# A change to a kernel

A Trainium2 kernel in raw Bass. Each change is traced through the code before it is run; then its result is given, and at the end why.

## The inputs

From the reference program:

~~~python
kernel_name = 'mk_perceiver_d1_seqx_r8_3b9205'
~~~

The reference program's inputs, by name, type and shape:

~~~text
x: float32 [32, 64, 512]
ctx_4096: float32 [32, 128, 512]
L0_xattn_Wq_d: float32 [512, 64]
L0_xattn_W_qk: float32 [64, 512]
L0_xattn_Wkv_d: float32 [512, 32]
L0_xattn_Wv_u: float32 [32, 512]
L0_attn_Wqkv: float32 [512, 384]
L0_attn_bqkv: float32 [384]
L0_attn_Wo: float32 [128, 512]
L0_attn_bo: float32 [512]
L0_ffn_weight: float32 [512, 512]
L0_ffn_hadamard: float32 [512, 512]
~~~

## The kernel

This version passes the check below. Parts that the changes do not touch are left out, as marked.

~~~python
from contextlib import ExitStack
import numpy as np
import concourse.bass as bass
from concourse import mybir
F32 = mybir.dt.float32
BF16 = mybir.dt.bfloat16
ALU = mybir.AluOpType
ACT = mybir.ActivationFunctionType
AX = mybir.AxisListType
P = 128
B, SQ, SKV, E = 32, 64, 128, 512
PAIRS = B // 2
EC = E // P
NH, LAT = 16, 32
LQ = E // 8
D2 = E // 4
EPS = 1e-5
ROUND = 1.5 * 2.0 ** 23
QMAX, QMIN, FLOOR = 7.0, -8.0, 1e-5
LOOP = (2, 6)
def perceiver_kernel(nc, x_rows, x_cols, ctx_cols, wq_d, w_qk, wkv_d, wv_u, wqkv, bqkv, wo, bo, weight, hadamard, out):
    with ExitStack() as ctx:
        def sb(name, shape, dt=F32):
            return ctx.enter_context(nc.sbuf_tensor(name, shape, dt))
        def sem(name):
            return ctx.enter_context(nc.semaphore(name))
# ... lines 27 to 31 left out
        wqkv_s = sb("wqkv_s", [P, EC, 3 * D2])
# ... lines 33 to 35 left out
        bv_wide = sb("bv_wide", [P, P])
        const_row = sb("const_row", [P, E])
        had_s = sb("had_s", [P, EC, E])
        w_rows = sb("w_rows", [P, EC, E])
        w_neg = sb("w_neg", [P, E])
        tern = sb("tern", [P, EC, E], BF16)
        tern_t = sb("tern_t", [P, EC, E], BF16)
# ... lines 43 to 47 left out
        scale_row = sb("scale_row", [P, E])
        ident = sb("ident", [P, P])
        ident_b = sb("ident_b", [P, P], BF16)
        fold = sb("fold", [P, LAT])
        fold4 = sb("fold4", [P, 4, LAT])
        mean_w = sb("mean_w", [P, P])
# ... lines 54 to 61 left out
        lat = sb("lat", [P, P + 2 * SKV])
# ... lines 63 to 79 left out
        x2t = sb("x2t", [P, EC, P])
        q2 = sb("q2", [P, P])
        k2 = sb("k2", [P, P])
# ... lines 83 to 90 left out
        x3 = sb("x3", [P, 2, E])
# ... lines 92 to 100 left out
        qscale = sb("qscale", [P, 1])
        z = sb("z", [P, E])
        qi = sb("qi", [P, E], BF16)
        qi_t = sb("qi_t", [P, EC, P], BF16)
        prod = sb("prod", [P, E])
        res = sb("res", [P, 2, E])
        ps = ctx.enter_context(nc.psum_tensor("ps", [P, 8, 512], F32))
        B1, B2, B3, B4 = 4, 5, 6, 7
        qit_bank = ps[:, B4, :].bitcast(BF16)[:, 0:E]
        ld_w = {k: sem("ld_" + k) for k in ("wq", "wkv", "wqk", "wv", "wqkv", "b", "wo", "w", "had")}
        ld_xt = [sem(f"ld_xt{i}") for i in range(2)]
        ld_ct = [sem(f"ld_ct{i}") for i in range(2)]
        ld_xr = [sem(f"ld_xr{i}") for i in range(2)]
        res_free = [sem(f"res_free{i}") for i in range(2)]
        (consts_set, ident_set, zero_wv, mean_made, wq_ready, wabs_done, wscale_done, whalf_done, neg_done,
         tern_done, ternt_made, ternt_read, fold_made, wide_done, row_made, row_read, cb_made, const_ready, bvw_done,
         hmean_made, had_ready) = [sem(n) for n in (
            "consts_set", "ident_set", "zero_wv", "mean_made", "wq_ready", "wabs_done", "wscale_done", "whalf_done",
            "neg_done", "tern_done", "ternt_made", "ternt_read", "fold_made", "wide_done", "row_made", "row_read",
            "cb_made", "const_ready", "bvw_done", "hmean_made", "had_ready")]
        made = {k: sem("made_" + k) for k in (
            "lat", "qt", "ckv", "s", "pt", "u", "xo", "x2t", "qk", "v", "s2", "p2t", "o2t", "wo", "x3t", "had", "qit", "int")}
        read = {k: sem("read_" + k) for k in (
            "lat", "qt", "ckv", "pt", "u", "xo", "x2t", "qk", "v", "p2t", "o2t", "wo", "x3t", "had", "qit", "int")}
        done = {k: sem("done_" + k) for k in (
            "stat1", "mv1", "aux1", "qk_scale", "mx", "nmx", "exp", "sum", "rsum", "xm", "stat2", "mv2", "aux2", "rstd2",
            "x2n", "x2b", "mx2", "nmx2", "exp2", "rsum2", "stat3", "mv3", "aux3", "rstd3", "floor3", "amax", "step", "qinv",
            "qi", "qscale", "res")}
        def after(eng, s, pair, per=1):
            if isinstance(pair, int) and pair < 0:
                return
            eng.wait_ge(s, (pair + 1) * per)
        def pipeline(body):
            def at(i):
                body(i, i // 2, i % 2, 0 <= i + 1 < PAIRS, 0 <= i < PAIRS, 0 <= i - 1 < PAIRS, 0 <= i - 2 < PAIRS)
            for i in range(-1, 2 * LOOP[0]):
                at(i)
            return at
        def looped(eng, body):
            at = pipeline(body)
            with eng.Fori(*LOOP) as j:
                body(j * 2, j, 0, True, True, True, True)
                body(j * 2 + 1, j, 1, True, True, True, True)
            for i in range(2 * LOOP[1], PAIRS + 2):
                at(i)
        block = ctx.enter_context(nc.Block())
        @block.sync
        def _(sp):
            def load_cols(pair, par):
                after(sp, made["lat"], pair - 2)
                sp.dma_start(xt[:, par], x_cols[bass.ds(pair, 1)].rearrange("o p c t -> (o p) c t")).then_inc(ld_xt[par], 16)
                sp.dma_start(ct[:, par], ctx_cols[bass.ds(pair, 1)].rearrange("o p c t -> (o p) c t")).then_inc(ld_ct[par], 16)
            def load_rows(pair, par):
                after(sp, read["xo"], pair - 2)
                sp.dma_start(xr[:, par], x_rows[bass.ds(pair, 1)].rearrange("o p e -> (o p) e")).then_inc(ld_xr[par], 16)
            def store(pair, par):
                after(sp, done["res"], pair)
                sp.dma_start(out[bass.ds(pair, 1)].rearrange("o p e -> (o p) e"), res[:, par]).then_inc(res_free[par], 16)
            sp.dma_start(wq_raw[:], wq_d.rearrange("(c p) n -> p c n", p=P)).then_inc(ld_w["wq"], 16)
            sp.dma_start(wkv_s[:], wkv_d.rearrange("(c p) n -> p c n", p=P)).then_inc(ld_w["wkv"], 16)
            load_cols(0, 0)
            for r in range(2):
                sp.dma_start(wqk2[64 * r:64 * r + 64, :], w_qk).then_inc(ld_w["wqk"], 16)
            load_rows(0, 0)
            load_cols(1, 1)
            for s in range(3):
                sp.dma_start(b_qkv[:, s:s + 1], bqkv.rearrange("(s p o) -> s p o", p=P, o=1)[s]).then_inc(ld_w["b"], 16)
            sp.dma_start(bo_row[:], bo.rearrange("(o n) -> o n", o=1).to_broadcast([P, E])).then_inc(ld_w["b"], 16)
            sp.dma_start(w_rows[:], weight.rearrange("(c p) n -> p c n", p=P)).then_inc(ld_w["w"], 16)
            sp.dma_start(wo_s[:], wo).then_inc(ld_w["wo"], 16)
            sp.wait_ge(zero_wv, 1)
            for r in range(4):
                sp.dma_start(wv_bd[32 * r:32 * r + 32, :, 32 * r:32 * r + 32],
                             wv_u.rearrange("l (c r d) -> l c r d", c=EC, r=4)[:, :, r, :]).then_inc(ld_w["wv"], 16)
            load_rows(1, 1)
            sp.dma_start(had_s[:], hadamard.rearrange("(c p) n -> p c n", p=P)).then_inc(ld_w["had"], 16)
            sp.dma_start(wqkv_s[:], wqkv.rearrange("(c p) n -> p c n", p=P)).then_inc(ld_w["wqkv"], 16)
            load_cols(2, 0)
            def body(i, k, par, front, cross, self_, quant):
                pre = isinstance(i, int)
                if not pre or 3 <= i < PAIRS + 3:
                    store(i - 3, 1 - par)
                if not pre or 0 <= i < PAIRS - 3:
                    load_cols(i + 3, 1 - par)
                if not pre or 1 <= i < PAIRS - 1:
                    load_rows(i + 1, 1 - par)
            looped(sp, body)
            store(PAIRS - 1, (PAIRS - 1) % 2)
            for par in range(2):
                sp.wait_ge(res_free[par], 16 * (1 + PAIRS // 2))
        @block.gpsimd
        def _(pool):
            nc.gpsimd.memset(mean_w[:], 1.0 / E).then_inc(consts_set, 1)
            nc.gpsimd.memset(power[:], -0.5).then_inc(consts_set, 1)
            nc.gpsimd.memset(ident[:], 0.0).then_inc(ident_set, 1)
            nc.gpsimd.memset(ident_b[:], 0.0).then_inc(ident_set, 1)
            nc.gpsimd.memset(p2[:], 0.0).then_inc(consts_set, 1)
            pool.wait_ge(ident_set, 2)
            for m in (ident, ident_b):
                nc.gpsimd.affine_select(out=m[:], in_=m[:], compare_op=ALU.not_equal, fill=1.0, base=0,
                                        pattern=[[-1, P]], channel_multiplier=1).then_inc(ident_set, 1)
            nc.gpsimd.memset(wv_bd[:], 0.0).then_inc(zero_wv, 1)
            pool.wait_ge(consts_set, 3)
            for par in range(2):
                nc.gpsimd.memset(res[:, par, 0:1], 0.0).then_inc(res_free[par], 16)
            def body(i, k, par, front, cross, self_, quant):
                if self_:
                    after(pool, done["aux2"], i - 1)
                    after(pool, done["x2n"], i - 2)
                    after(pool, made["x2t"], i - 2)
                    nc.gpsimd.tensor_tensor(rstd2[:], aux2[:, 0:1], power[:], ALU.pow).then_inc(done["rstd2"], 1)
                    pool.wait_ge(consts_set, 3)
                    after(pool, done["rstd2"], i - 1)
                    nc.gpsimd.tensor_scalar(x2n[:], x2[:], aux2[:, 1:2], rstd2[:], ALU.add, ALU.mult)\
                        .then_inc(done["x2n"], 1)
                if quant:
                    after(pool, done["aux3"], i - 2)
                    after(pool, done["step"], i - 3)
                    nc.gpsimd.tensor_tensor(rstd3[:], aux3[:], power[:], ALU.pow).then_inc(done["rstd3"], 1)
                    pool.wait_ge(consts_set, 3)
                    after(pool, done["rstd3"], i - 2)
                    nc.gpsimd.tensor_scalar(floor3[:], aux3[:], rstd3[:], FLOOR, ALU.mult, ALU.mult)\
                        .then_inc(done["floor3"], 1)
                if self_:
                    if isinstance(i, int) and i == 1:
                        pool.wait_ge(const_ready, 1)
                    after(pool, read["wo"], i - 2)
                    nc.gpsimd.tensor_tensor(x2b[:], x2[:], const_row[:], ALU.add).then_inc(done["x2b"], 1)
                if front:
                    after(pool, done["aux1"], i + 1)
                    nc.gpsimd.tensor_tensor(qk_scale[:], aux1[:], power[:], ALU.pow).then_inc(done["qk_scale"], 1)
                if quant:
                    after(pool, read["int"], i - 2)
                    pool.wait_ge(res_free[par], k * 16)
                    nc.gpsimd.tensor_tensor(res[:, par], prod[:], x3[:, par], ALU.add).then_inc(done["res"], 1)
            looped(pool, body)
        @block.scalar
        def _(act):
            def copy(dst, src):
                return nc.scalar.activation(dst, src, ACT.Copy)
            def body(i, k, par, front, cross, self_, quant):
                def exps(h0, h1):
                    for h in range(h0, h1):
                        last = nc.scalar.activation(prob[:, h, :], ps[:, h // 4, (h % 4) * P:(h % 4) * P + P], ACT.Exp,
                                                    bias=nmx[:, h:h + 1], scale=qk_scale[:])
                    return last
                def pt_copy(r):
                    after(act, made["pt"], i * 4 + r)
                    copy(prob_t[:, r, :, :], ps[:, r, :].rearrange("p (c t) -> p c t", c=EC)).then_inc(read["pt"], 1)
                if cross:
                    after(act, done["nmx"], i * 2)
                    exps(0, 4)
                if quant:
                    after(act, made["x3t"], i - 2)
                    after(act, made["had"], i - 3)
                    copy(x3t[:], ps[:, B2, :].rearrange("p (c t) -> p c t", c=EC)).then_inc(read["x3t"], 1)
                if cross:
                    exps(4, 8).then_inc(done["exp"], 1)
                if front:
                    after(act, made["lat"], i + 1)
                    copy(lat[:], ps[:, B3, 0:P + 2 * SKV]).then_inc(read["lat"], 1)
                if cross:
                    after(act, done["nmx"], i * 2 + 1)
                    exps(8, 12)
                if self_:
                    after(act, made["x2t"], i - 1)
                    copy(x2t[:], ps[:, B2, :].rearrange("p (c t) -> p c t", c=EC)).then_inc(read["x2t"], 1)
                if cross:
                    exps(12, 16).then_inc(done["exp"], 1)
                    if isinstance(i, int) and i == 1:
                        act.wait_ge(ternt_made, 1)
                        copy(tern_t[:, 0:2, :], ps[:, B4, :].bitcast(BF16).rearrange("p (c o) -> p c o", c=2))\
                            .then_inc(ternt_read, 1)
                    pt_copy(0)
                    pt_copy(1)
                if self_:
                    after(act, made["qk"], i - 1)
                    if isinstance(i, int) and i == 1:
                        act.wait_ge(ld_w["b"], 64)
                    nc.scalar.activation(q2[:], ps[:, B1, 0:P], ACT.Identity, bias=b_qkv[:, 0:1])
                    nc.scalar.activation(k2[:], ps[:, B1, P:2 * P], ACT.Identity, bias=b_qkv[:, 1:2])\
                        .then_inc(read["qk"], 1)
                    after(act, made["v"], i - 1)
                    copy(v2[:], ps[:, B2, 0:P]).then_inc(read["v"], 1)
                if cross:
                    pt_copy(2)
                    pt_copy(3)
                if front:
                    after(act, made["qt"], i + 1)
                    copy(q_t[:], ps[:, B2, :].rearrange("p (c b q) -> p b c q", c=EC, b=2)).then_inc(read["qt"], 1)
                if self_:
                    after(act, done["nmx2"], i - 1)
# ... lines 293 to 297 left out
                if front:
                    after(act, made["ckv"], i + 1)
                    copy(ckv[:, 1 - par], ps[:, B1, 0:2 * SKV + 2 * LAT]).then_inc(read["ckv"], 1)
                if self_:
                    after(act, made["p2t"], i - 1)
                    copy(p2t[:], ps[:, B3, 0:P]).then_inc(read["p2t"], 1)
                if isinstance(i, int) and i == 0:
                    act.wait_ge(row_made, 1)
                    copy(scale_row[:], ps[:, B4, :]).then_inc(row_read, 1)
                if isinstance(i, int) and i == 1:
                    act.wait_ge(ternt_made, 2)
                    copy(tern_t[:, 2:4, :], ps[:, B4, :].bitcast(BF16).rearrange("p (c o) -> p c o", c=2))\
                        .then_inc(ternt_read, 1)
                if cross:
                    after(act, made["u"], i)
                    after(act, made["xo"], i - 1)
                    copy(u_t[:], ps[:, B2, :].rearrange("p (c t) -> p c t", c=EC)).then_inc(read["u"], 1)
                if self_:
                    after(act, made["o2t"], i - 1)
                    after(act, made["wo"], i - 2)
                    copy(o2t[:], ps[:, B3, 0:P]).then_inc(read["o2t"], 1)
            looped(act, body)
        @block.vector
        def _(dve):
            V = nc.vector
            dve.wait_ge(mean_made, 1)
            dve.wait_ge(ld_w["wq"], 16)
            V.tensor_tensor(wq_c[:], wq_raw[:], ps[:, B4, 0:LQ].unsqueeze(1).to_broadcast([P, EC, LQ]),
                            ALU.subtract).then_inc(wq_ready, 1)
            dve.wait_ge(ident_set, 4)
            V.tensor_reduce(fold[:], ident[:].rearrange("p (r l) -> p l r", r=4), AX.X, ALU.add).then_inc(fold_made, 1)
            dve.wait_ge(fold_made, 1)
            V.tensor_copy(fold4[:], fold[:].unsqueeze(1).to_broadcast([P, 4, LAT])).then_inc(fold_made, 1)
            def ternary():
                dve.wait_ge(ld_w["w"], 16)
                V.tensor_reduce(w_abs[:], w_rows[:], AX.X, ALU.add, apply_absolute_value=True).then_inc(wabs_done, 1)
                dve.wait_ge(wabs_done, 1)
                V.tensor_scalar(w_scale[:], w_abs[:], 1.0 / E, FLOOR, ALU.mult, ALU.max).then_inc(wscale_done, 1)
                dve.wait_ge(wscale_done, 1)
                V.tensor_scalar(w_half[:], w_scale[:], 0.5, None, ALU.mult)
                V.tensor_scalar(w_nhalf[:], w_scale[:], -0.5, None, ALU.mult).then_inc(whalf_done, 1)
                V.tensor_copy(w_wide[:], w_scale[:].unsqueeze(2).to_broadcast([P, EC, P])).then_inc(wide_done, 1)
                dve.wait_ge(whalf_done, 1)
                for c in range(EC):
# ... lines 342 to 347 left out
            def body(i, k, par, front, cross, self_, quant):
                def largest(pair, half):
                    h = slice(8 * half, 8 * half + 8)
                    V.tensor_reduce(mx[:, h], ps[:, 2 * half:2 * half + 2, :].rearrange("p r (c k) -> p (r c) k", c=EC),
                                    AX.X, ALU.max).then_inc(done["mx"], 1)
                    after(dve, done["qk_scale"], pair)
                    dve.wait_ge(done["mx"], pair * 2 + 1 + half)
                    V.tensor_scalar(nmx[:, h], mx[:, h], qk_scale[:], -1.0, ALU.mult, ALU.mult).then_inc(done["nmx"], 1)
                def sums(half):
                    h = slice(8 * half, 8 * half + 8)
                    dve.wait_ge(done["exp"], i * 2 + 1 + half)
                    V.tensor_reduce(sum_a[:, h], prob[:, h, :], AX.X, ALU.add).then_inc(done["sum"], 1)
# ... lines 360 to 386 left out
                if quant:
# ... lines 388 to 393 left out
                    after(dve, done["floor3"], i - 3)
                    V.tensor_scalar(aux3[:], mv3[:, 1:2], EPS, None, ALU.add).then_inc(done["aux3"], 1)
                    after(dve, made["had"], i - 2)
                    V.tensor_reduce(amax[:], ps[:, B4, :], AX.X, ALU.max, apply_absolute_value=True)\
# ... lines 398 to 405 left out
                    after(dve, done["qinv"], i - 2)
                    V.tensor_scalar(z[:], ps[:, B4, :], qinv[:], ROUND, ALU.mult, ALU.add).then_inc(read["had"], 1)
                    after(dve, read["had"], i - 2)
                    V.tensor_scalar(qi[:], z[:], ROUND, QMAX, ALU.subtract, ALU.min).then_inc(done["qi"], 1)
                if cross:
                    after(dve, done["rsum"], i - 1)
                    sums(0)
                    sums(1)
                if quant:
                    after(dve, made["qit"], i - 2)
                    V.tensor_scalar(qi_t[:], qit_bank.rearrange("p (c t) -> p c t", c=EC), QMIN, None, ALU.max)\
                        .then_inc(read["qit"], 1)
                if isinstance(i, int) and i == 1:
                    dve.wait_ge(hmean_made, 1)
                    V.tensor_tensor(had_s[:], had_s[:], ps[:, B4, :].unsqueeze(1).to_broadcast([P, EC, E]), ALU.subtract)\
                        .then_inc(had_ready, 1)
                if front:
                    dve.wait_ge(ld_xr[1 - par], (k + par + 1) * 16)
                    after(dve, made["lat"], i + 1)
                    V.bn_stats(stat1[:], xr[:, 1 - par]).then_inc(done["stat1"], 1)
                    dve.wait_ge(ld_w["wq"], 16)
                    after(dve, done["stat1"], i + 1)
                    V.bn_aggr(mv1[:], stat1[:]).then_inc(done["mv1"], 1)
                    after(dve, done["mv1"], i + 1)
                    after(dve, done["qk_scale"], i)
                    V.tensor_scalar(aux1[:], mv1[:, 1:2], EPS, float(LAT), ALU.add, ALU.mult).then_inc(done["aux1"], 1)
                if self_:
                    after(dve, made["s2"], i - 1)
                    V.tensor_reduce(mx2[:], ps[:, B3, 0:SQ], AX.X, ALU.max).then_inc(done["mx2"], 1)
                    after(dve, done["mx2"], i - 1)
                    V.tensor_scalar(nmx2[:], mx2[:], -float(D2) ** -0.5, None, ALU.mult).then_inc(done["nmx2"], 1)
                if cross:
                    after(dve, done["sum"], i, 2)
# ... lines 439 to 444 left out
                if quant:
                    after(dve, read["int"], i - 3)
                    V.tensor_scalar(qscale[:], step_raw[:], rstd3[:], None, ALU.mult).then_inc(done["qscale"], 1)
                    after(dve, made["int"], i - 2)
                    after(dve, done["qscale"], i - 2)
                    after(dve, done["res"], i - 3)
                    if isinstance(i, int) and i == 2:
                        dve.wait_ge(row_read, 1)
                    V.scalar_tensor_tensor(prod[:], ps[:, B4, :], qscale[:], scale_row[:], ALU.mult, ALU.mult)\
                        .then_inc(read["int"], 1)
                if front:
                    after(dve, made["s"], i + 1)
                    largest(i + 1, 0)
# ... lines 458 to 464 left out
            looped(dve, body)
        @block.tensor
        def _(pe):
            pe.wait_ge(consts_set, 3)
            pe.wait_ge(ld_w["wq"], 16)
            for c in range(EC):
                mm = pe.matmul(ps[:, B4, 0:LQ], mean_w[:], wq_raw[:, c, :], start=(c == 0), stop=(c == EC - 1))
            mm.then_inc(mean_made, 1)
            pe.wait_ge(ident_set, 4)
            pe.wait_ge(wq_ready, 1)
            def wide_bias():
                pe.wait_ge(bvw_done, 1)
                pe.wait_ge(ld_w["wo"], 16)
                pe.matmul(ps[:, B4, :], bv_wide[:], wo_s[:], start=True, stop=True).then_inc(cb_made, 1)
            def wide_scale():
                pe.wait_ge(wide_done, 1)
                pe.wait_ge(const_ready, 1)
                for o in range(EC):
                    mm = pe.matmul(ps[:, B4, o * P:(o + 1) * P], w_wide[:, o, :], ident[:], start=True, stop=True)
                mm.then_inc(row_made, 1)
            def hadamard_mean():
                pe.wait_ge(ld_w["had"], 16)
                pe.wait_ge(row_read, 1)
                for c in range(EC):
                    mm = pe.matmul(ps[:, B4, :], mean_w[:], had_s[:, c, :], start=(c == 0), stop=(c == EC - 1))
                mm.then_inc(hmean_made, 1)
            def ternary_transposed(half):
                if half == 0:
                    pe.wait_ge(tern_done, EC)
                    pe.wait_ge(had_ready, 1)
                else:
                    pe.wait_ge(ternt_read, 1)
                for c in range(2):
                    for o in range(EC):
                        col = (EC * c + o) * P
                        mm = pe.transpose(ps[:, B4, :].bitcast(BF16)[:, col:col + P],
                                          tern[:, o, (2 * half + c) * P:(2 * half + c + 1) * P], ident_b[:])
                mm.then_inc(ternt_made, 1)
            def body(i, k, par, front, cross, self_, quant):
                first = isinstance(i, int)
                def transposed(r):
                    if r % 2 == 0:
                        pe.wait_ge(done["exp"], i * 2 + r // 2 + 1)
                    for c in range(EC):
                        mm = pe.transpose(ps[:, r, c * P:(c + 1) * P], prob[:, 4 * r + c, :], ident[:])
                    mm.then_inc(made["pt"], 1)
                if self_:
                    after(pe, read["u"], i - 1)
                    if first and i == 1:
                        pe.wait_ge(ld_w["wv"], 64)
                    for c in range(EC):
                        mm = pe.matmul(ps[:, B1, c * P:(c + 1) * P], u_t[:, c, :], wv_bd[:, c, :], start=True, stop=True)
                    mm.then_inc(made["xo"], 1)
                if quant:
                    after(pe, read["wo"], i - 2)
                    for c in range(EC):
                        mm = pe.transpose(ps[:, B2, c * P:(c + 1) * P], x3[:, par, c * P:(c + 1) * P], ident[:])
                    mm.then_inc(made["x3t"], 1)
                if front:
                    pe.wait_ge(ld_xt[1 - par], (k + par + 1) * 16)
                    for h in range(2):
                        for t in range(2):
                            c = 2 * t + h
# ... lines 528 to 530 left out
                    if first and i == -1:
                        pe.wait_ge(ld_w["wkv"], 16)
                    for c in range(EC):
                        mm = pe.matmul(ps[32 * c:32 * c + 32, B3, P:P + 2 * SKV], wkv_s[:, c, :], ct[:, 1 - par, c, :],
                                       start=True, stop=True)
                    mm.then_inc(made["lat"], 1)
                if first and i == 0:
                    wide_bias()
                if first and i == 1:
                    hadamard_mean()
                if quant:
                    after(pe, read["x3t"], i - 2)
                    after(pe, read["int"], i - 3)
                    if first and i == 2:
                        pe.wait_ge(ternt_read, 2)
                    for c in range(EC):
                        mm = pe.matmul(ps[:, B4, :], x3t[:, c, :], had_s[:, c, :], start=(c == 0), stop=(c == EC - 1))
                    mm.then_inc(made["had"], 1)
                if self_:
                    after(pe, done["x2n"], i - 1)
                    for c in range(EC):
                        mm = pe.transpose(ps[:, B2, c * P:(c + 1) * P], x2n[:, c * P:(c + 1) * P], ident[:])
                    mm.then_inc(made["x2t"], 1)
                if cross:
                    transposed(0)
                    transposed(1)
                if self_:
                    after(pe, read["x2t"], i - 1)
                    if first and i == 1:
                        pe.wait_ge(ld_w["wqkv"], 16)
                    for s in range(2):
                        for c in range(EC):
                            mm = pe.matmul(ps[:, B1, s * P:(s + 1) * P], wqkv_s[:, c, s * P:(s + 1) * P], x2t[:, c, :],
                                           start=(c == 0), stop=(c == EC - 1))
                    mm.then_inc(made["qk"], 1)
                    for c in range(EC):
                        mm = pe.matmul(ps[:, B2, 0:P], x2t[:, c, :], wqkv_s[:, c, 2 * P:3 * P],
                                       start=(c == 0), stop=(c == EC - 1))
                    mm.then_inc(made["v"], 1)
                if first and i == 1:
                    ternary_transposed(0)
                if quant:
                    after(pe, done["qi"], i - 2)
                    for c in range(EC):
                        mm = pe.transpose(qit_bank[:, c * P:(c + 1) * P], qi[:, c * P:(c + 1) * P], ident_b[:])
                    mm.then_inc(made["qit"], 1)
                if cross:
                    transposed(2)
                    transposed(3)
                if self_:
                    after(pe, read["qk"], i - 1)
                    if front:
                        after(pe, read["lat"], i + 1)
                    for bb in range(2):
                        h = slice(64 * bb, 64 * bb + 64)
                        mm = pe.matmul(ps[h, B3, 0:SQ], q2[:, h], k2[:, h], start=True, stop=True)
                    mm.then_inc(made["s2"], 1)
                if front:
                    after(pe, read["lat"], i + 1)
                    if self_:
                        after(pe, read["v"], i - 1)
                    if first and i == -1:
                        pe.wait_ge(ld_w["wqk"], 32)
                        pe.wait_ge(fold_made, 2)
                    for c in range(EC):
# ... lines 596 to 601 left out
                        mm = pe.matmul(ps[:, B1, 2 * SKV + LAT * bb:2 * SKV + LAT * (bb + 1)],
                                       lat[:, P + SKV * bb:P + SKV * (bb + 1)], fold[:], start=True, stop=True)
                    mm.then_inc(made["ckv"], 1)
                if cross:
                    pe.wait_ge(read["pt"], i * 4 + 4)
                    if front:
                        after(pe, read["qt"], i + 1)
# ... lines 609 to 617 left out
                if self_:
                    after(pe, done["exp2"], i - 1, 2)
                    pe.transpose(ps[:, B3, 0:P], p2[:], ident[:]).then_inc(made["p2t"], 1)
                if first and i == 0:
                    wide_scale()
                if first and i == 1:
                    ternary_transposed(1)
                if quant:
                    after(pe, read["qit"], i - 2)
                    for c in range(EC):
                        mm = pe.matmul(ps[:, B4, :], qi_t[:, c, :], tern_t[:, c, :], start=(c == 0), stop=(c == EC - 1))
                    mm.then_inc(made["int"], 1)
                if self_:
                    after(pe, read["p2t"], i - 1)
                    after(pe, read["v"], i - 1)
                    pe.matmul(ps[:, B3, 0:P], v2[:], p2t[:], start=True, stop=True).then_inc(made["o2t"], 1)
                if front:
                    after(pe, read["qt"], i + 1)
# ... lines 636 to 642 left out
                                mm = pe.matmul(ps[64 * bb:64 * bb + 64, r, c * P:(c + 1) * P], q_t[g, bb, c, :],
                                               ckv[g, 1 - par, bb * SKV:(bb + 1) * SKV], start=True, stop=True)
                    mm.then_inc(made["s"], 1)
                if self_:
                    after(pe, read["o2t"], i - 1)
                    pe.matmul(ps[:, B3, :], o2t[:], wo_s[:], start=True, stop=True).then_inc(made["wo"], 1)
            looped(pe, body)
def kernel(x, ctx_4096, L0_xattn_Wq_d, L0_xattn_W_qk, L0_xattn_Wkv_d, L0_xattn_Wv_u, L0_attn_Wqkv, L0_attn_bqkv,
# ... lines 651 to 664 left out
    for name, a in named:
        a = np.ascontiguousarray(a)
        arrays[name] = a
        args.append(nc.dram_tensor(name, a.shape, mybir.dt.from_np(a.dtype), kind="ExternalInput").ap())
    args.append(nc.dram_tensor("y", (PAIRS, P, E), F32, kind="ExternalOutput").ap())
# ... lines 670 to 673 left out
~~~

## The check

Each version is built for the chip and then run in the instruction-level simulator with its race detector on. The run must end, and the outputs must be finite and agree with the reference within bounds. A version can fail by a data race, a semaphore race, a deadlock, NaN or inf, wrong values, a read of memory that it has not written, or a refusal by the build. The simulator fills memory that was never written with NaN and refuses most reads of bytes that still belong to an earlier tile. The race detector takes semaphore waits and drains, with what follows from them, as order. Queue order serves between TensorE's matmuls and transposes, except in the row-tile case below; on another engine it does not order a compute instruction's write after an earlier compute instruction's read, whatever the distance. It also counts as data races, when nothing orders them, two engines on one PSUM bank and 32-partition quadrant, reads included; two matmuls from different row tiles of one tiling mode into one bank and quadrant; and two Pool instructions in which different Q7 cores both read or both write the same 16 partitions, the cores being counted from each operand's start partition. A wait on an engine's compute instruction covers its earlier compute instructions. Most reads of SBUF or PSUM bytes last written under another tensor's name are refused, padding included.

## Change 1, to the kernel above

~~~diff
--- before.py
+++ after.py
@@ -36,6 +36,7 @@
         bv_wide = sb("bv_wide", [P, P])
         const_row = sb("const_row", [P, E])
         had_s = sb("had_s", [P, EC, E])
+        had_mean = sb("had_mean", [P, E])
         w_rows = sb("w_rows", [P, EC, E])
         w_neg = sb("w_neg", [P, E])
         tern = sb("tern", [P, EC, E], BF16)
@@ -112,12 +113,14 @@
         ld_ct = [sem(f"ld_ct{i}") for i in range(2)]
         ld_xr = [sem(f"ld_xr{i}") for i in range(2)]
         res_free = [sem(f"res_free{i}") for i in range(2)]
+        last_stored = sem("last_stored")
         (consts_set, ident_set, zero_wv, mean_made, wq_ready, wabs_done, wscale_done, whalf_done, neg_done,
          tern_done, ternt_made, ternt_read, fold_made, wide_done, row_made, row_read, cb_made, const_ready, bvw_done,
-         hmean_made, had_ready) = [sem(n) for n in (
+         hmean_made, hmean_read, had_ready, half_int, half_prod, half_res) = [sem(n) for n in (
             "consts_set", "ident_set", "zero_wv", "mean_made", "wq_ready", "wabs_done", "wscale_done", "whalf_done",
             "neg_done", "tern_done", "ternt_made", "ternt_read", "fold_made", "wide_done", "row_made", "row_read",
-            "cb_made", "const_ready", "bvw_done", "hmean_made", "had_ready")]
+            "cb_made", "const_ready", "bvw_done", "hmean_made", "hmean_read", "had_ready", "half_int", "half_prod",
+            "half_res")]
         made = {k: sem("made_" + k) for k in (
             "lat", "qt", "ckv", "s", "pt", "u", "xo", "x2t", "qk", "v", "s2", "p2t", "o2t", "wo", "x3t", "had", "qit", "int")}
         read = {k: sem("read_" + k) for k in (
@@ -185,9 +188,13 @@
                 if not pre or 1 <= i < PAIRS - 1:
                     load_rows(i + 1, 1 - par)
             looped(sp, body)
-            store(PAIRS - 1, (PAIRS - 1) % 2)
+            for h in range(2):
+                sp.wait_ge(half_res, h + 1)
+                cols = slice(h * E // 2, (h + 1) * E // 2)
+                sp.dma_start(out[PAIRS - 1][:, cols], res[:, (PAIRS - 1) % 2, cols]).then_inc(last_stored, 16)
+            sp.wait_ge(last_stored, 32)
             for par in range(2):
-                sp.wait_ge(res_free[par], 16 * (1 + PAIRS // 2))
+                sp.wait_ge(res_free[par], 16 * (1 + PAIRS // 2 - par))
         @block.gpsimd
         def _(pool):
             nc.gpsimd.memset(mean_w[:], 1.0 / E).then_inc(consts_set, 1)
@@ -203,6 +210,10 @@
             pool.wait_ge(consts_set, 3)
             for par in range(2):
                 nc.gpsimd.memset(res[:, par, 0:1], 0.0).then_inc(res_free[par], 16)
+            def hadamard_centred():
+                pool.wait_ge(hmean_read, 1)
+                for c in range(EC):
+                    nc.gpsimd.tensor_tensor(had_s[:, c], had_s[:, c], had_mean[:], ALU.subtract).then_inc(had_ready, 1)
             def body(i, k, par, front, cross, self_, quant):
                 if self_:
                     after(pool, done["aux2"], i - 1)
@@ -226,10 +237,12 @@
                         pool.wait_ge(const_ready, 1)
                     after(pool, read["wo"], i - 2)
                     nc.gpsimd.tensor_tensor(x2b[:], x2[:], const_row[:], ALU.add).then_inc(done["x2b"], 1)
+                if isinstance(i, int) and i == 1:
+                    hadamard_centred()
                 if front:
                     after(pool, done["aux1"], i + 1)
                     nc.gpsimd.tensor_tensor(qk_scale[:], aux1[:], power[:], ALU.pow).then_inc(done["qk_scale"], 1)
-                if quant:
+                if quant and not (isinstance(i, int) and i == PAIRS + 1):
                     after(pool, read["int"], i - 2)
                     pool.wait_ge(res_free[par], k * 16)
                     nc.gpsimd.tensor_tensor(res[:, par], prod[:], x3[:, par], ALU.add).then_inc(done["res"], 1)
@@ -268,9 +281,8 @@
                 if cross:
                     exps(12, 16).then_inc(done["exp"], 1)
                     if isinstance(i, int) and i == 1:
-                        act.wait_ge(ternt_made, 1)
-                        copy(tern_t[:, 0:2, :], ps[:, B4, :].bitcast(BF16).rearrange("p (c o) -> p c o", c=2))\
-                            .then_inc(ternt_read, 1)
+                        act.wait_ge(hmean_made, 1)
+                        copy(had_mean[:], ps[:, B4, :]).then_inc(hmean_read, 1)
                     pt_copy(0)
                     pt_copy(1)
                 if self_:
@@ -301,17 +313,18 @@
                 if self_:
                     after(act, made["p2t"], i - 1)
                     copy(p2t[:], ps[:, B3, 0:P]).then_inc(read["p2t"], 1)
-                if isinstance(i, int) and i == 0:
+                if isinstance(i, int) and i == 1:
                     act.wait_ge(row_made, 1)
                     copy(scale_row[:], ps[:, B4, :]).then_inc(row_read, 1)
-                if isinstance(i, int) and i == 1:
-                    act.wait_ge(ternt_made, 2)
-                    copy(tern_t[:, 2:4, :], ps[:, B4, :].bitcast(BF16).rearrange("p (c o) -> p c o", c=2))\
-                        .then_inc(ternt_read, 1)
                 if cross:
                     after(act, made["u"], i)
                     after(act, made["xo"], i - 1)
                     copy(u_t[:], ps[:, B2, :].rearrange("p (c t) -> p c t", c=EC)).then_inc(read["u"], 1)
+                if isinstance(i, int) and i == 0:
+                    for half, bank in ((0, B4), (1, B3)):
+                        act.wait_ge(ternt_made, half + 1)
+                        copy(tern_t[:, 2 * half:2 * half + 2, :],
+                             ps[:, bank, :].bitcast(BF16).rearrange("p (c o) -> p c o", c=2)).then_inc(ternt_read, 1)
                 if self_:
                     after(act, made["o2t"], i - 1)
                     after(act, made["wo"], i - 2)
@@ -415,10 +428,6 @@
                     after(dve, made["qit"], i - 2)
                     V.tensor_scalar(qi_t[:], qit_bank.rearrange("p (c t) -> p c t", c=EC), QMIN, None, ALU.max)\
                         .then_inc(read["qit"], 1)
-                if isinstance(i, int) and i == 1:
-                    dve.wait_ge(hmean_made, 1)
-                    V.tensor_tensor(had_s[:], had_s[:], ps[:, B4, :].unsqueeze(1).to_broadcast([P, EC, E]), ALU.subtract)\
-                        .then_inc(had_ready, 1)
                 if front:
                     dve.wait_ge(ld_xr[1 - par], (k + par + 1) * 16)
                     after(dve, made["lat"], i + 1)
@@ -445,13 +454,25 @@
                 if quant:
                     after(dve, read["int"], i - 3)
                     V.tensor_scalar(qscale[:], step_raw[:], rstd3[:], None, ALU.mult).then_inc(done["qscale"], 1)
-                    after(dve, made["int"], i - 2)
+                    if not (isinstance(i, int) and i == PAIRS + 1):
+                        after(dve, made["int"], i - 2)
                     after(dve, done["qscale"], i - 2)
                     after(dve, done["res"], i - 3)
                     if isinstance(i, int) and i == 2:
                         dve.wait_ge(row_read, 1)
-                    V.scalar_tensor_tensor(prod[:], ps[:, B4, :], qscale[:], scale_row[:], ALU.mult, ALU.mult)\
-                        .then_inc(read["int"], 1)
+                    if isinstance(i, int) and i == PAIRS + 1:
+                        for h in range(2):
+                            cols = slice(h * E // 2, (h + 1) * E // 2)
+                            dve.wait_ge(half_int, h + 1)
+                            dve.wait_ge(res_free[par], k * 16)
+                            V.scalar_tensor_tensor(prod[:, cols], ps[:, B4 - h, 0:E // 2], qscale[:], scale_row[:, cols],
+                                                   ALU.mult, ALU.mult).then_inc(half_prod, 1)
+                            dve.wait_ge(half_prod, h + 1)
+                            V.tensor_tensor(res[:, par, cols], prod[:, cols], x3[:, par, cols], ALU.add)\
+                                .then_inc(half_res, 1)
+                    else:
+                        V.scalar_tensor_tensor(prod[:], ps[:, B4, :], qscale[:], scale_row[:], ALU.mult, ALU.mult)\
+                            .then_inc(read["int"], 1)
                 if front:
                     after(dve, made["s"], i + 1)
                     largest(i + 1, 0)
@@ -465,11 +486,16 @@
             looped(dve, body)
         @block.tensor
         def _(pe):
+            def keep_busy(count, bank):
+                for _ in range(count):
+                    pe.matmul(ps[:, bank, 0:P], mean_w[:], mean_w[:], start=True, stop=True)
             pe.wait_ge(consts_set, 3)
+            keep_busy(4, 0)
             pe.wait_ge(ld_w["wq"], 16)
             for c in range(EC):
                 mm = pe.matmul(ps[:, B4, 0:LQ], mean_w[:], wq_raw[:, c, :], start=(c == 0), stop=(c == EC - 1))
             mm.then_inc(mean_made, 1)
+            keep_busy(1, 0)
             pe.wait_ge(ident_set, 4)
             pe.wait_ge(wq_ready, 1)
             def wide_bias():
@@ -478,26 +504,26 @@
                 pe.matmul(ps[:, B4, :], bv_wide[:], wo_s[:], start=True, stop=True).then_inc(cb_made, 1)
             def wide_scale():
                 pe.wait_ge(wide_done, 1)
-                pe.wait_ge(const_ready, 1)
+                pe.wait_ge(hmean_read, 1)
                 for o in range(EC):
                     mm = pe.matmul(ps[:, B4, o * P:(o + 1) * P], w_wide[:, o, :], ident[:], start=True, stop=True)
                 mm.then_inc(row_made, 1)
             def hadamard_mean():
                 pe.wait_ge(ld_w["had"], 16)
-                pe.wait_ge(row_read, 1)
+                pe.wait_ge(ternt_read, 1)
                 for c in range(EC):
                     mm = pe.matmul(ps[:, B4, :], mean_w[:], had_s[:, c, :], start=(c == 0), stop=(c == EC - 1))
                 mm.then_inc(hmean_made, 1)
-            def ternary_transposed(half):
+            def ternary_transposed(half, bank):
+                pe.wait_ge(tern_done, EC)
                 if half == 0:
-                    pe.wait_ge(tern_done, EC)
-                    pe.wait_ge(had_ready, 1)
+                    pe.wait_ge(const_ready, 1)
                 else:
-                    pe.wait_ge(ternt_read, 1)
+                    pe.wait_ge(read["lat"], 2)
                 for c in range(2):
                     for o in range(EC):
                         col = (EC * c + o) * P
-                        mm = pe.transpose(ps[:, B4, :].bitcast(BF16)[:, col:col + P],
+                        mm = pe.transpose(ps[:, bank, :].bitcast(BF16)[:, col:col + P],
                                           tern[:, o, (2 * half + c) * P:(2 * half + c + 1) * P], ident_b[:])
                 mm.then_inc(ternt_made, 1)
             def body(i, k, par, front, cross, self_, quant):
@@ -516,11 +542,15 @@
                         mm = pe.matmul(ps[:, B1, c * P:(c + 1) * P], u_t[:, c, :], wv_bd[:, c, :], start=True, stop=True)
                     mm.then_inc(made["xo"], 1)
                 if quant:
+                    if first and i == PAIRS + 1:
+                        keep_busy(3, 0)
                     after(pe, read["wo"], i - 2)
                     for c in range(EC):
                         mm = pe.transpose(ps[:, B2, c * P:(c + 1) * P], x3[:, par, c * P:(c + 1) * P], ident[:])
                     mm.then_inc(made["x3t"], 1)
                 if front:
+                    if first and i == 1:
+                        pe.wait_ge(ternt_read, 2)
                     pe.wait_ge(ld_xt[1 - par], (k + par + 1) * 16)
                     for h in range(2):
                         for t in range(2):
@@ -534,15 +564,16 @@
                         mm = pe.matmul(ps[32 * c:32 * c + 32, B3, P:P + 2 * SKV], wkv_s[:, c, :], ct[:, 1 - par, c, :],
                                        start=True, stop=True)
                     mm.then_inc(made["lat"], 1)
-                if first and i == 0:
-                    wide_bias()
                 if first and i == 1:
                     hadamard_mean()
                 if quant:
+                    if first and i >= PAIRS:
+                        keep_busy(2, 0)
                     after(pe, read["x3t"], i - 2)
                     after(pe, read["int"], i - 3)
                     if first and i == 2:
-                        pe.wait_ge(ternt_read, 2)
+                        pe.wait_ge(row_read, 1)
+                        pe.wait_ge(had_ready, EC)
                     for c in range(EC):
                         mm = pe.matmul(ps[:, B4, :], x3t[:, c, :], had_s[:, c, :], start=(c == 0), stop=(c == EC - 1))
                     mm.then_inc(made["had"], 1)
@@ -551,44 +582,7 @@
                     for c in range(EC):
                         mm = pe.transpose(ps[:, B2, c * P:(c + 1) * P], x2n[:, c * P:(c + 1) * P], ident[:])
                     mm.then_inc(made["x2t"], 1)
-                if cross:
-                    transposed(0)
-                    transposed(1)
-                if self_:
-                    after(pe, read["x2t"], i - 1)
-                    if first and i == 1:
-                        pe.wait_ge(ld_w["wqkv"], 16)
-                    for s in range(2):
-                        for c in range(EC):
-                            mm = pe.matmul(ps[:, B1, s * P:(s + 1) * P], wqkv_s[:, c, s * P:(s + 1) * P], x2t[:, c, :],
-                                           start=(c == 0), stop=(c == EC - 1))
-                    mm.then_inc(made["qk"], 1)
-                    for c in range(EC):
-                        mm = pe.matmul(ps[:, B2, 0:P], x2t[:, c, :], wqkv_s[:, c, 2 * P:3 * P],
-                                       start=(c == 0), stop=(c == EC - 1))
-                    mm.then_inc(made["v"], 1)
-                if first and i == 1:
-                    ternary_transposed(0)
-                if quant:
-                    after(pe, done["qi"], i - 2)
-                    for c in range(EC):
-                        mm = pe.transpose(qit_bank[:, c * P:(c + 1) * P], qi[:, c * P:(c + 1) * P], ident_b[:])
-                    mm.then_inc(made["qit"], 1)
-                if cross:
-                    transposed(2)
-                    transposed(3)
-                if self_:
-                    after(pe, read["qk"], i - 1)
-                    if front:
-                        after(pe, read["lat"], i + 1)
-                    for bb in range(2):
-                        h = slice(64 * bb, 64 * bb + 64)
-                        mm = pe.matmul(ps[h, B3, 0:SQ], q2[:, h], k2[:, h], start=True, stop=True)
-                    mm.then_inc(made["s2"], 1)
-                if front:
-                    after(pe, read["lat"], i + 1)
-                    if self_:
-                        after(pe, read["v"], i - 1)
+                def projected():
                     if first and i == -1:
                         pe.wait_ge(ld_w["wqk"], 32)
                         pe.wait_ge(fold_made, 2)
@@ -602,6 +596,65 @@
                         mm = pe.matmul(ps[:, B1, 2 * SKV + LAT * bb:2 * SKV + LAT * (bb + 1)],
                                        lat[:, P + SKV * bb:P + SKV * (bb + 1)], fold[:], start=True, stop=True)
                     mm.then_inc(made["ckv"], 1)
+                if cross:
+                    if first and i == 0:
+                        keep_busy(10, B1)
+                    transposed(0)
+                    transposed(1)
+                if first and i == 0:
+                    after(pe, read["lat"], i + 1)
+                    projected()
+                    wide_bias()
+                if self_:
+                    if first and i == PAIRS:
+                        keep_busy(2, 0)
+                    after(pe, read["x2t"], i - 1)
+                    if first and i == 1:
+                        pe.wait_ge(ld_w["wqkv"], 16)
+                    for s in range(2):
+                        for c in range(EC):
+                            mm = pe.matmul(ps[:, B1, s * P:(s + 1) * P], wqkv_s[:, c, s * P:(s + 1) * P], x2t[:, c, :],
+                                           start=(c == 0), stop=(c == EC - 1))
+                    mm.then_inc(made["qk"], 1)
+                    for c in range(EC):
+                        mm = pe.matmul(ps[:, B2, 0:P], x2t[:, c, :], wqkv_s[:, c, 2 * P:3 * P],
+                                       start=(c == 0), stop=(c == EC - 1))
+                    mm.then_inc(made["v"], 1)
+                if quant:
+                    if first and i == PAIRS + 1:
+                        keep_busy(10, 0)
+                    after(pe, done["qi"], i - 2)
+                    for c in range(EC):
+                        mm = pe.transpose(qit_bank[:, c * P:(c + 1) * P], qi[:, c * P:(c + 1) * P], ident_b[:])
+                    mm.then_inc(made["qit"], 1)
+                if cross:
+                    transposed(2)
+                    transposed(3)
+                if first and i == 0:
+                    keep_busy(4, B3)
+                if first and i == 1:
+                    wide_scale()
+                if self_:
+                    if first and i == PAIRS:
+                        keep_busy(2, 0)
+                    after(pe, read["qk"], i - 1)
+                    if front:
+                        after(pe, read["lat"], i + 1)
+                    for bb in range(2):
+                        h = slice(64 * bb, 64 * bb + 64)
+                        mm = pe.matmul(ps[h, B3, 0:SQ], q2[:, h], k2[:, h], start=True, stop=True)
+                    mm.then_inc(made["s2"], 1)
+                    if first and i == PAIRS:
+                        keep_busy(5, 0)
+                if front and not (first and i == 0):
+                    if first and i == -1:
+                        keep_busy(1, 0)
+                    after(pe, read["lat"], i + 1)
+                    if self_:
+                        after(pe, read["v"], i - 1)
+                    projected()
+                    if first and i == -1:
+                        keep_busy(2, 0)
                 if cross:
                     pe.wait_ge(read["pt"], i * 4 + 4)
                     if front:
@@ -618,15 +671,20 @@
                 if self_:
                     after(pe, done["exp2"], i - 1, 2)
                     pe.transpose(ps[:, B3, 0:P], p2[:], ident[:]).then_inc(made["p2t"], 1)
-                if first and i == 0:
-                    wide_scale()
-                if first and i == 1:
-                    ternary_transposed(1)
-                if quant:
+                if quant:
+                    if first and i == PAIRS + 1:
+                        keep_busy(2, 0)
                     after(pe, read["qit"], i - 2)
-                    for c in range(EC):
-                        mm = pe.matmul(ps[:, B4, :], qi_t[:, c, :], tern_t[:, c, :], start=(c == 0), stop=(c == EC - 1))
-                    mm.then_inc(made["int"], 1)
+                    if first and i == PAIRS + 1:
+                        for h in range(2):
+                            for c in range(EC):
+                                mm = pe.matmul(ps[:, B4 - h, 0:E // 2], qi_t[:, c, :],
+                                               tern_t[:, c, h * E // 2:(h + 1) * E // 2], start=(c == 0), stop=(c == EC - 1))
+                            mm.then_inc(half_int, 1)
+                    else:
+                        for c in range(EC):
+                            mm = pe.matmul(ps[:, B4, :], qi_t[:, c, :], tern_t[:, c, :], start=(c == 0), stop=(c == EC - 1))
+                        mm.then_inc(made["int"], 1)
                 if self_:
                     after(pe, read["p2t"], i - 1)
                     after(pe, read["v"], i - 1)
@@ -643,7 +701,12 @@
                                 mm = pe.matmul(ps[64 * bb:64 * bb + 64, r, c * P:(c + 1) * P], q_t[g, bb, c, :],
                                                ckv[g, 1 - par, bb * SKV:(bb + 1) * SKV], start=True, stop=True)
                     mm.then_inc(made["s"], 1)
-                if self_:
+                if first and i == 0:
+                    ternary_transposed(0, B4)
+                    ternary_transposed(1, B3)
+                if self_:
+                    if first and i == PAIRS:
+                        keep_busy(1, 0)
                     after(pe, read["o2t"], i - 1)
                     pe.matmul(ps[:, B3, :], o2t[:], wo_s[:], start=True, stop=True).then_inc(made["wo"], 1)
             looped(pe, body)
~~~

### Trace

1. Hunks in order.
- New SBUF `had_mean` [P,E]; new semaphores `last_stored`, `hmean_read`, `half_int`, `half_prod`, `half_res`.
- SP: the last store is split in two halves; the final `res_free` waits change.
- Pool: `hadamard_centred()` at i=1; no `res` add at i=17.
- ACT: `had_mean` copy from B4 at i=1; `scale_row` copy moved to i=1; both `tern_t` copies at i=0, from B4 and B3.
- DVE: `had_s` subtraction removed; i=17 works in halves from B4 and B3.
- PE: `keep_busy` matmuls into columns 0:128 of banks 0, B1, B3; the B4 chain is reordered; `projected()` moves earlier at i=0; the last "int" matmul is split.

Partly left out: `body` on ACT, DVE and PE, `ternary`, `kernel`. PAIRS=16; i runs -1..17, static for -1..3 and 12..17.

2. SP counts. `res_free[par]` starts at 16 from the memset. `store(i-3, 1-par)` runs for i=3..17, pairs 0..14. Slot 0 takes 0,2,…,14, eight stores, 16·9=144. Slot 1 takes 1,…,13, seven stores, 16·8=128. The waits are 16·(9−0)=144 and 16·(9−1)=128; they match. `last_stored` is waited only at its full 32. `done["res"]` reaches 15 from Pool i=2..16, and `store(14)` waits for 15.

3. DVE at i=17 (k=8, par=1). `wait_ge(res_free[1],128)` covers the store of pair 13 out of `res[:,1]`. `after(done["res"],14)` covers Pool's last read of `prod`. Half 0 reads B4 after `half_int≥1` while PE writes B3, a different bank. Half 1 reads B3 after `half_int≥2`. The earlier B3 reader is the `wo` evacuation of pair 15, covered by PE's `after(pe, read["wo"], 15)` at the top of i=17. B4's `qit` read is covered by `after(pe, read["qit"], 15)`. `half_prod` orders each `prod` write before its read. One PSUM input per instruction, which is legal.

4. B4 chain at start-up, writer then reader:
- `wq` mean, DVE read, `wq_ready` waited by PE.
- `wide_bias` (i=0), reader unprinted, signalling `const_ready`.
- `ternary_transposed(0,B4)` waits `const_ready`.
- ACT copy, `ternt_read`=1; `hadamard_mean` waits `ternt_read≥1`.
- ACT copy to `had_mean`, `hmean_read`; `wide_scale` waits on it.
- ACT `scale_row` copy, `row_read`; the "had" matmul at i=2 waits `row_read≥1` and `had_ready≥4`.

Each overwrite of B4 has its wait. Pool writes `had_s` after `hmean_read`, which follows `hmean_made`, so PE's read of `had_s` is done. Pool operands are all SBUF and start at partition 0. `had_mean` is written whole before Pool reads it.

5. B3 at i=0. `ternary_transposed(1,B3)` waits `read["lat"]≥2`, the copy of pair 1's `lat`. PE at i=1 waits `ternt_read≥2` before the `lat` matmuls into B3. `keep_busy(4,B3)` follows `after(pe, read["lat"], 1)` in the same trip, so ACT's B3 read is finished. `tern_t` is read first at i=2, behind `ternt_read≥2`. B3 has no open gap.

6. `keep_busy(10,B1)` at i=0. The earlier B1 access is ACT's i=-1 `copy(ckv…, ps[:,B1,…])`. PE's `s` matmuls at i=-1 read `ckv`; the wait for it lies in left-out lines 636–642. Among printed lines, the preceding PE waits at i=0 are only `ld_xt[1]`, so the order rests on that wait, which the `ckv` operand requires. The next B1 writer is `projected()`, in TensorE queue order. `mean_w` is covered by `consts_set≥3`.

7. `projected()` at i=0 writes B2 (`qt`) and B1 (`ckv`) for pair 1. Prior B2 reader: the `q_t` copy of pair 0, covered by `after(pe, read["qt"], 0)` at i=-1. It needs `read["lat"]≥2`, which ACT gives after `exps(4,8)`, depending on `done["nmx"]` and `made["lat"]`, both earlier. ACT's copies of `q_t` and `ckv` for pair 1 keep their place after `pt_copy(3)`, behind `made["pt"]`≥4, which follows the `s` matmuls of pair 0. No cycle appears.

8. `keep_busy(…,0)` at i=-1 and before. Bank 0 is first read after `made["s"]` for pair 0, and the `s` matmuls come later on PE. The `s` matmuls slice `q_t[g,…]` by row group and the dummy is full-array, a different tiling mode. They overwrite with `start=True`. Nothing collides.

9. `keep_busy(…,0)` at i=16 and 17. Does anything still read bank 0? At i=14 `front` writes `s` for pair 15. At i=15 (`cross`), ACT's exps read bank 0, then `pt_copy(0)`. PE waits `read["pt"]≥64` at i=15, which covers those ACT reads. DVE's `largest(15,0)` precedes `done["nmx"]`, then the exps, then `done["exp"]`, which PE waits in `transposed`. Unprinted lines 609–617 write `u` in B2 from SBUF `prob_t`. At i=16 `front` and `cross` are false, so bank 0 is idle for the dummies.

10. Deadlock test at i=0 and 1. PE's end of i=0 waits `tern_done≥4` and `const_ready`. Both come from left-out DVE lines; `cb_made` is now raised mid-i=0, `tern_done` needs the `w` load and `ternary`. Before the change `wide_scale` at i=0 already waited `const_ready` and `wide_done`, ahead of the `s` matmuls; the new wait sits after `made["s"]`, later, so it cannot block `largest(1,0)`. `wide_bias` moved later, behind `transposed(1)`, which needs `done["exp"]≥1`, hence `nmx` half 0 from `largest(0,0)` at i=-1. The reader of `cb_made` is not printed, so its position relative to that is not established here.

11. ACT at i=0 waits `ternt_made` after the `u` copy, at the end of its trip; PE's transposes need only `read["qt"]`, the `ckv` copy and `read["lat"]`, all earlier on ACT. PE at i=1 starts with `xo` (needs `read["u"]≥1`, raised before the `tern_t` copies). ACT at i=1 waits `hmean_made` after `made["x2t"]`; PE issues `hadamard_mean` before `x2t`. ACT waits `row_made` after the `p2t` copy; `wide_scale` precedes `s2` on PE. These orders are consistent.

12. Pool at i=1. `hadamard_centred` waits `hmean_read` after `x2n` is signalled, so PE's `x2t` is free. It precedes `qk_scale` for pair 2. ACT reaches the `had_mean` copy after `exps(12,16)` of pair 1, needing `qk_scale` pair 1 from Pool i=0. Is `qk_scale` overwritten while exps read it? Its gate `done["aux1"]` is unchanged, and the new wait only delays it. DVE lost `wait_ge(hmean_made,1)`; its later i=1 accesses carry their own `after` waits, and `had_s` moved to Pool.

13. Weighing. Counts at the tail match, every printed B3, B4 and bank-0 reuse has a wait, and no printed wait forms a cycle. The riskiest new access is the transpose into B3 at the end of i=0, closed by `read["lat"]≥2` before it and `ternt_read≥2` after it. The remaining doubt is the unprinted DVE position of `const_ready` and `tern_done`. The forecast is a pass.

Verdict before the run: it passes the check (chance of passing: 72 in 100).

### Result

The version passed the check. It also gave the right result on a Trainium2 chip.

## Why change 1 passed

A near version failed with a data race:

~~~text
PsumBankConflict: PSUM bank conflict (core 0): Activation READ(ps) and the earlier PE WRITE(ps) both use PSUM bank 3, partitions 0-31, and nothing orders them: the earlier instruction is PE instruction #105 and engine Activation is only synchronized with PE instructions through #101.
Prior Instruction I-2043 :  PE Matmult out=[dt.float32@ps_set+1536:[[4096, 128], [1, 128]]] in=[dt.float32@mean_w_set:[[128, 128], [1, 128]], dt.float32@mean_w_set:[[128, 128], [1, 128]]] start_tensor_calc=True stop_tensor_calc=True tile_size=(128, 128) tile_position=(0, 0) 
[cut]
~~~

From that version to this one:

~~~diff
--- before.py
+++ after.py
@@ -632,5 +632,5 @@
                     transposed(3)
                 if first and i == 0:
-                    keep_busy(4, 3)
+                    keep_busy(4, B3)
                 if first and i == 1:
                     wide_scale()
~~~

The weakest point is the set of `keep_busy` matmuls. They write `ps[:, bank, 0:P]` and increment no semaphore, so a reader is ordered after them only through a later PE increment.

The near version called `keep_busy(4, 3)` at i=0, directly after `transposed(3)`. Banks 0 to 3 hold the transposed probabilities, while `B3` is 6. The message's offset 1536 is 3·512, bank 3, and both inputs are `mean_w`. The Activation read is `pt_copy(3)` at i=0: it is the only printed ACT read of bank 3 between `exps(12, 16)` of pair 0, which PE waits for before `transposed(2)`, and the exps of pair 1, which follow `made["s"]`. Its wait `after(act, made["pt"], i * 4 + r)` covers PE only through #101, likely the last transpose, and four dummies then end at #105.

The rule comes from the check and from the Trainium skill's "PSUM — Partial Sum Buffer": two engines on one bank and quadrant need a semaphore between them. The dummies also overwrite columns that the copy reads. That version on a chip: not run.

`keep_busy(4, B3)` moves the writes to bank 6. ACT's `lat` copy from that bank is finished, because PE passed `after(pe, read["lat"], i + 1)`, value 2, before `projected()`. The next printed use is `ternary_transposed(1, B3)`, in TensorE order. ACT reads it after `ternt_made` reaches 2, which also covers the dummies.

The trace in hindsight. Step 5 decided it: it closed `keep_busy(4,B3)` with `read["lat"]` at 2, the line the near version got wrong. Step 13 ranked the B3 transposes as riskier instead.

Step 11 is false in "need only `read["qt"]`, the `ckv` copy and `read["lat"]`". At i=0 PE also waits on ACT for `done["exp"]` at 2 and `read["pt"]` at 4, then on `tern_done` and `const_ready`. The ACT increments come before its `ternt_made` waits, so the conclusion stands.

Steps 3, 4, 6, 7, 8, 9 and 10 rested partly on left-out lines. The pass settles the doubts over `const_ready`, `tern_done` and the B1 dummies: no deadlock and no race was reported.

To carry over. When filler matmuls that signal nothing are added to keep TensorE busy, resolve each bank argument to its number. Then check that every other engine's access to that bank is either waited for before the filler or gated by an increment on a PE matmul or transpose issued after it, and that the filler overwrites no columns still to be read.
